# A change to a kernel

A Trainium2 kernel in raw Bass. Each change is traced through the code before it is run; then its result is given, and at the end why.

## The inputs

From the reference program:

~~~python
kernel_name = 'mk_decoder_preln_d1_seqx_r4_d37e57'
~~~

The reference program's inputs, by name, type and shape:

~~~text
x: float32 [4, 1024, 256]
ctx_1024: float32 [4, 77, 256]
L0_attn_time_decay: float32 [64]
L0_attn_time_first: float32 [64]
L0_attn_W_key: float32 [64, 256]
L0_attn_W_value: float32 [64, 256]
L0_attn_W_output: float32 [256, 64]
L0_attn_W_shift: float32 [256, 256]
L0_attn_shift_gate: float32 [256]
L0_attn_ln_w: float32 [256]
L0_attn_ln_b: float32 [256]
L0_xattn_wq: float32 [256, 256]
L0_xattn_bq: float32 [256]
L0_xattn_wk: float32 [256, 256]
L0_xattn_bk: float32 [256]
L0_xattn_wv: float32 [256, 256]
L0_xattn_bv: float32 [256]
L0_xattn_wo: float32 [256, 256]
L0_xattn_bo: float32 [256]
L0_ffn_Wg: float32 [16, 256]
L0_ffn_bg: float32 [16]
L0_ffn_Wgu: float32 [16, 256, 512]
L0_ffn_bgu: float32 [16, 512]
L0_ffn_Wd: float32 [16, 256, 256]
L0_ffn_bd: float32 [16, 256]
~~~

## The kernel

This version passes the check below. Parts that the changes do not touch are left out, as marked.

~~~python
from contextlib import ExitStack
import concourse.bass as bass
from concourse import mybir
ALU = mybir.AluOpType
ACT = mybir.ActivationFunctionType
AX = mybir.AxisListType
F32 = mybir.dt.float32
F16 = mybir.dt.float16
I32 = mybir.dt.int32
U32 = mybir.dt.uint32
ds = bass.ds
P = 128
D = 256
DC = D // P
B, T, KEYS = 4, 1024, 77
NTOK = B * T
# ... lines 17 to 19 left out
S = 64
HEADS, HD = 16, 16
HG = 8
GK = HG * KEYS
NCH = -(-GK // P)
LAST = GK - (NCH - 1) * P
GT = 4
GTOK = GT * P
GROUPS = TILES // GT
NEXP, TOPK, E = 16, 2, 256
# ... lines 30 to 58 left out
C_BQ, C_BK = _cols(DC), _cols(DC)
# ... lines 60 to 63 left out
Q_WK, Q_WV, Q_BV, Q_CTX = 0, DC * D, 2 * DC * D, 2 * DC * D + D
Q_ALL = Q_CTX + DC * B * KEYS
# ... lines 66 to 73 stand in the diff
WEX = 2 * PIECES * PW
# ... lines 75 to 81 stand in the diff
            return ctx.enter_context(nc.sbuf_tensor(name, shape, dt))
        def sem(name):
            return ctx.enter_context(nc.semaphore(name))
        X = sb("X", [P, TILES, D], F32)
# ... lines 86 to 97 stand in the diff
        ON16 = sb("ON16", [P, P], F16)
        BEX = sb("BEX", [P, F + E], F16)
# ... lines 100 to 107 left out
        AR = sb("AR", [P, 9744], F32)
        def ar(at, n, dt=F32):
            v = AR[:, at:at + n]
            return v if dt == F32 else v.bitcast(dt)
# ... lines 112 to 118 left out
        ST = ar(8704, 2 * GTOK).rearrange("p (h t) -> p h t", h=2)
        PB = ar(0, NCH * GTOK).rearrange("p (n t) -> p n t", n=NCH)
# ... lines 121 to 128 stand in the diff
        META = ar(4100, IN * 2).rearrange("p (b w) -> p b w", b=IN)
        CG = ar(1028, 2 * E).rearrange("p (b e) -> p b e", b=2)
        CT = ar(1540, 2 * E).rearrange("p (b e) -> p b e", b=2)
        CU = ar(2052, 2 * E).rearrange("p (b e) -> p b e", b=2)
        CGD = ar(2564, 2 * E).rearrange("p (b e) -> p b e", b=2)
        GH = ar(3076, E, F16).rearrange("p (b c t) -> p b c t", b=2, c=DC)
        GL = ar(3332, E, F16).rearrange("p (b c t) -> p b c t", b=2, c=DC)
# ... lines 136 to 149 left out
        Y01 = w_words[:, 0:TOPK * TILES * D].rearrange("p (i k d) -> p i k d", k=TOPK, i=TILES)
# ... lines 151 to 156 stand in the diff
        SCR = spare(7, 1)[:, F + E:]
# ... lines 158 to 161 left out
        XN = [tiles(ar(0, 16 * D)), tiles(w2[:, 0:16 * D])]
        XNT = [turned(ar(4096, 16 * D)), turned(w2[:, 16 * D:])]
        XST = [halves(ar(4096, 16 * D)), halves(w2[:, 16 * D:])]
        RS = sb("RS", [P, 2, 2, 16], F32)
        MVQ = sb("MVQ", [P, TILES, 2], F32)
        RSQ = sb("RSQ", [P, 2, TILES], F32)
        STAT3 = sb("STAT3", [P, GT, 6], F32)
# ... lines 169 to 175 stand in the diff
        I8 = sb("I8", [P, GT, 8], U32)
# ... lines 177 to 185 left out
        SC = [bank(0), bank(1)]
        MXP = bank(2, 2)
        NUM, DEN = bank(4), bank(5)
        WA, WB = bank(6), bank(7)
        WK = [WA, WB]
        MXB = MXP[:, :].rearrange("p (b n) -> p b n", b=2)
        TRA, SHA, KVA, OUA = [SC[0], SC[1]], [MXB[:, 0], MXB[:, 1]], [NUM, DEN], [WA, WB]
        LGP, UPP, ONP = MXB[:, 0, 320:384], MXB[:, 0, 384:448], MXB[:, 1, 384:448]
        MTP = [MXB[0:2 * HEADS, h, 320:448].bitcast(F16) for h in range(2)]
        GUP, GTP, YP = [MXB[:, 0], MXB[:, 1]], [NUM, DEN], [WA, WB]
# ... lines 196 to 205 stand in the diff
        names += """xq_r t_mm xqT_r q_mm qh_r ql_r mx_mm mx_r mh_s mh_r mt_mm mT_r sc_mm exp_r pv_mm rec_s at_r
            xb_r out_mm x2_r""".split()
# ... lines 208 to 213 left out
        SCT = [s["sct0"], s["sct1"]]
        RINS = [s[f"rin{i}"] for i in range(IN)]
# ... lines 216 to 222 stand in the diff
                      for h in range(2)]
# ... lines 224 to 231 left out
        def _(sp):
            def xload(q):
                sp.dma_start(X[:, 8 * q:8 * q + 8, :], x_t[:, 8 * q:8 * q + 8, :]).then_inc(XIN[q], 16)
            xload(0)
            sp.dma_start(CST[:, :], cst).then_inc(s["cst_in"], 16)
            xload(1)
            xload(2)
# ... lines 239 to 277 stand in the diff
            sp.dma_start(xs_rows[NEXP * CAP:XS_ROWS, :], PAD).then_inc(s["pads0"], 16)
            sp.wait_ge(s["pads0"], 16 * (NEXP // 2 + 1))
            sp.wait_ge(s["pads1"], 16 * (NEXP // 2))
# ... lines 281 to 309 left out
        def _(pool):
            n1 = [0]
            def c1(ins):
                n1[0] += 1
                ins.then_inc(s["consts1"], 1)
            def sel(v, op, base, pattern, cm, fill=0.0):
                pool.wait_ge(s["consts1"], n1[0])
                c1(pool.affine_select(out=v, in_=v, compare_op=op, fill=fill, base=base, pattern=pattern,
                                      channel_multiplier=cm))
# ... lines 319 to 324 left out
            def root(mv, rs, k, scale=1.0, alone=False):
# ... lines 326 to 334 left out
                return pool.tensor_scalar(rs[:, 1], rs[:, 1], -1.0, 0.0, ALU.mult, ALU.add)
# ... lines 336 to 346 stand in the diff
            c1(pool.iota(TOK[:, :], [[P, TILES]], base=0, channel_multiplier=1))
            pool.wait_ge(s["consts1"], n1[0])
# ... lines 349 to 355 left out
            pool.tensor_copy(RUN[:, 0, :], ECAP[:, :]).then_inc(s["consts_ready"], 1)
# ... lines 357 to 374 left out
            def split(n, q):
                pool.wait_ge(s["w_hi"], n + 1).then_inc(s["pool_past"], 1)
                w = W16[:, ds(n, 1), :, :].rearrange("p a v w -> p (a v) w")
                pool.tensor_tensor(w[:, 1], STG[:, q], w[:, 0], ALU.subtract).then_inc(s["w_split"], 1)
# ... lines 379 to 402 stand in the diff
                root(MVQ[:, 8 * u:8 * u + 8], RSQ[:, :, 8 * u:8 * u + 8], 8 + u).then_inc(s["rsq_r"], 1)
            def add_bo(g):
                pool.wait_ge(s["xq_r"], 4 * g + 4)
                for j in range(GT):
                    xt = X[:, ds(g * GT + j, 1), :].rearrange("p a d -> p (a d)")
                    ins = pool.tensor_tensor(xt, xt, CST[:, C_BO:C_BO + D], ALU.add)
# ... lines 409 to 418 left out
            def scatter(g, par):
                pool.wait_ge(s["lo_r"], g + 1).then_inc(s["pool_past"], 1)
                pool.wait_ge(s["slot_r"], g + 1).then_inc(s["pool_past"], 1)
                for j in range(GT):
                    for k in range(TOPK):
                        pool.indirect_dma_start(
                            xs_rows, bass.IndirectOffsetOnAxis(ap=SLOT[:, par, k, j:j + 1], axis=0),
                            RB[:, par, j, :], None, bounds_check=XS_ROWS - 1, oob_is_err=True)\
                            .then_inc(SCT[par], 16)
# ... lines 428 to 443 stand in the diff
                    kcur(b + 1, nextk)
            body(0, 0, 0, False, False, nextk=1)
# ... lines 446 to 450 left out
            body(GROUPS - 1, B - 1, 1, nxt=False)
            body(GROUPS, B, 0, attn=False)
# ... lines 453 to 459 stand in the diff
                pool.indirect_dma_start(
                    y_rows, bass.IndirectOffsetOnAxis(ap=NIX[:, k:k + 1], axis=0), CY[:, k, :], None,
                    bounds_check=TOPK * NTOK - 1, oob_is_err=False).then_inc(YSC[k], 16)
# ... lines 463 to 470 left out
        def _(act):
            act.wait_ge(s["cst_in"], 16)
            act.activation(CST[:, C_GATE:C_GATE + D], CST[:, C_GATE:C_GATE + D], ACT.Tanh, scale=0.5)\
# ... lines 474 to 481 stand in the diff
                act.wait_ge(s["w_scaled"], n + 1).then_inc(s["act_past"], 1)
                act.activation(W16[:, ds(n, 1), 0, :].rearrange("p a w -> p (a w)"), STG[:, q], ACT.Copy)\
                    .then_inc(s["w_hi"], 1)
            def norm_a(p, k, stage, n):
                src = X[:, 16 * p + k, :] if stage == 0 else XN[p][:, k, :]
                act.activation(XN[p][:, k, :], src, ACT.Identity, scale=RS[:, p, 0, n:n + 1],
                               bias=RS[:, p, 1, n:n + 1]).then_inc(s["a_nrm"], 1)
# ... lines 489 to 511 left out
            def wkv_exp(w):
                act.wait_ge(s["a_kv"], w + 1)
                if w:
                    act.wait_ge(s["a_scan"], w)
                act.activation(TW, KVA[0][:, :], ACT.Tanh, scale=0.5, bias=SMALL[:, 5:6]).then_inc(s["a_tanh"], 1)
                act.wait_ge(s["a_tanh"], w + 1)
                act.activation(TW, TW, ACT.Exp, scale=SMALL[:, 4:5], bias=SMALL[:, 4:5]).then_inc(s["a_exp"], 1)
# ... lines 519 to 528 left out
            act.wait_ge(s["kv_bias_ready"], 1)
# ... lines 530 to 539 stand in the diff
                        act.wait_ge(s["t_mm"], 2 * g).then_inc(s["act_past"], 1)
                    if not isinstance(g, int) or g >= 3:
                        act.wait_ge(s["lo_r"], g - 2).then_inc(s["act_past"], 1)
                        act.wait_ge(s["t3_mm"], 2 * (g - 2)).then_inc(s["act_past"], 1)
# ... lines 544 to 546 left out
            def evac_t(g):
                for r in range(2):
                    act.wait_ge(s["t_mm"], 2 * g + r + 1)
                    act.activation(XQT[:, :, 2 * r * P:2 * (r + 1) * P],
                                   WK[r][:, :].rearrange("p (j c t) -> p c j t", j=2, c=DC),
                                   ACT.Copy).then_inc(s["xqT_r"], 1)
# ... lines 553 to 559 stand in the diff
                for h in range(2):
# ... lines 561 to 571 stand in the diff
                for j in range(GT):
                    act.activation(X3[:, j, :], X[:, ds(g * GT + j, 1), :].rearrange("p a d -> p (a d)"),
# ... lines 574 to 591 left out
            def body(g, b, par, out=True, log=True, attn=True, nxt=True):
                first = isinstance(g, int) and g == 0
                if attn:
                    for c in range(NCH):
                        exps(g, 0, c, first)
                        if nxt and c < GT:
# ... lines 598 to 606 stand in the diff
                    for c in range(NCH):
                        exps(g, 1, c)
                if out:
                    norm_3(g - 1)
                    rows_hi(g - 1, 1 - par, b - 1 + par)
                if nxt:
                    evac_q(g + 1, 1 - par)
# ... lines 614 to 622 stand in the diff
                    evac_t3(g - 1)
            act.wait_ge(s["a_kv"], 2)
# ... lines 625 to 633 left out
            with act.Fori(1, B - 1) as b:
                body(b * 2, b, 0)
                body(b * 2 + 1, b, 1)
            body(GROUPS - 2, B - 1, 0)
# ... lines 638 to 643 stand in the diff
            def c_gh(n, q):
# ... lines 645 to 651 left out
                act.activation(CY[:, k], YP[k % 2][:, 0:D], ACT.Copy, scale=1.0 / YS).then_inc(s["cy_r"], 1)
# ... lines 653 to 658 stand in the diff
            for n in range(2, IN):
# ... lines 660 to 675 left out
        def _(pe):
            def turn_a(u, p, k):
# ... lines 678 to 680 left out
                for c in range(DC):
                    mm = pe.transpose(TRA[u % 2][:, c * P:(c + 1) * P], XN[p][:, k, c * P:(c + 1) * P], ID32[:, :])
                mm.then_inc(s["a_turn"], 1)
            def shift(p, turns):
                for n, k in enumerate(ORDER):
# ... lines 686 to 689 left out
                    for c in range(DC):
                        mm = pe.matmul(SHA[n % 2][:, 0:D], XNT[p][:, c, o * P:(o + 1) * P], cst_w(C_WSH, D, c),
# ... lines 692 to 770 left out
            def turn(src, ready, g, mm_sem):
                for r in range(2):
                    pe.wait_ge(ready, 4 * g + 2 * (r + 1))
                    for j in range(2):
                        for c in range(DC):
                            at = (j * DC + c) * P
                            mm = pe.transpose(WK[r][:, at:at + P], src[:, 2 * r + j, c * P:(c + 1) * P], ID32[:, :])
# ... lines 778 to 784 left out
            def s1_q(g):
                pe.wait_ge(s["xqT_r"], 2 * g + 2)
                for m in range(DC):
                    for c in range(DC):
                        mm = pe.matmul(WK[m][:, :], CST[:, C_WQ + c * D + m * P:C_WQ + c * D + (m + 1) * P],
                                       XQT[:, c, :], start=(c == 0), stop=(c == DC - 1))
                    mm.then_inc(s["q_mm"], 1)
            def s1_max(g, par, b, bp):
                for u in range(16):
                    j, m, half = u // 4, u // 2 % 2, u % 2
                    if u == 0:
                        pe.wait_ge(s["qh_r"], 2 * g + 2)
# ... lines 797 to 845 stand in the diff
            def s2_out(g):
                pe.wait_ge(s["at_r"], 2 * g + 2)
                if isinstance(g, int) and g == 0:
                    pe.wait_ge(s["ql_r"], 4)
                else:
                    pe.wait_ge(s["x3T_r"], 2 * g)
                for j in range(GT):
                    for c in range(DC):
                        mm = pe.matmul(WK[j // 2][:, (j % 2) * D:(j % 2 + 1) * D], AT[:, c, j * P:(j + 1) * P],
# ... lines 855 to 861 left out
            def s3_logits(g):
                pe.wait_ge(s["x3T_r"], 2 * g + 2)
                for j in range(GT):
                    for c in range(DC):
                        mm = pe.matmul(LGP[:, j * NEXP:(j + 1) * NEXP], X3T[:, c, j * P:(j + 1) * P],
                                       cst_w(C_WG, NEXP, c), start=(c == 0), stop=(c == DC - 1))
                mm.then_inc(s["lg_mm"], 1)
            def s3_prefix(g):
                pe.wait_ge(s["ms_r"], g + 1)
                ms = MS16[:, :, :].rearrange("p j e -> p (j e)")
                pe.matmul(UPP, UP16[:, :], ms, start=True, stop=True)
# ... lines 873 to 886 stand in the diff
                    s3_prefix(g - 2)
                if attn:
                    s2_pv(g, b, 0)
                if nxt:
                    s1_q(g + 1)
                if attn:
                    if log and nxt:
# ... lines 894 to 900 stand in the diff
                if out:
# ... lines 902 to 920 stand in the diff
            s3_prefix(GROUPS - 1)
            pe.wait_ge(s["c_tabe"], 19)
            pe.wait_ge(s["run_s"], 5 * GROUPS)
            pe.matmul(NUM[:, 0:P], ON16[:, :], DIAG, start=True, stop=True).then_inc(s["c_mm"], 1)
# ... lines 925 to 938 left out
            def c_gu(n, k, t, e):
# ... lines 940 to 947 left out
                for c in range(DC):
                    mm = pe.matmul(GUP[q], XTS[:, k, 2 + c], w_at(e, c * 2 * PW, F), start=False,
# ... lines 950 to 998 left out
        def _(dve):
# ... lines 1000 to 1003 left out
                dve.tensor_copy(SMALL[:, 6:7], WA[:, 401:402]).then_inc(s["kv_bias_ready"], 1)
# ... lines 1005 to 1023 left out
            def biases():
# ... lines 1025 to 1030 left out
                dve.tensor_scalar(br[:, F:F + E], br[:, F:F + E], YS / ONE, None, ALU.mult).then_inc(s["bex_s"], 1)
                dve.wait_ge(s["bex_s"], 1)
                dve.tensor_copy(bx, br).then_inc(s["bex_s"], 1)
                dve.wait_ge(s["bex_s"], 2)
                dve.tensor_tensor(br, br, bx, ALU.subtract).then_inc(s["bex_s"], 1)
# ... lines 1036 to 1038 left out
                dve.tensor_copy(mlo, MK[0:2 * NEXP, 1:2]).then_inc(s["bex_s"], 1)
                dve.wait_ge(s["bex_s"], 4)
                dve.tensor_scalar(br, br, mlo, None, ALU.mult).then_inc(s["bex_s"], 1)
# ... lines 1042 to 1059 stand in the diff
                    for k in range(8 * q, 8 * q + 8):
                        ins = dve.bn_stats(STAT[:, p, k, :], X[:, 16 * p + k, :])
# ... lines 1062 to 1126 left out
            dve.tensor_scalar(gate, gate, -0.5, 0.5, ALU.mult, ALU.add).then_inc(s["wsh_done"], 1)
            dve.wait_ge(s["etf_exp"], 2)
            dve.tensor_scalar(SMALL[:, 2:4], CST[:, C_BK:C_BK + DC], 0.25, None, ALU.mult)
            dve.tensor_scalar(SMALL[:, 4:5], SMALL[:, 1:2], -0.5, None, ALU.mult).then_inc(s["small_ready"], 1)
# ... lines 1131 to 1144 left out
            stats_q(1)
# ... lines 1146 to 1153 stand in the diff
                    dve.wait_ge(s["mx_mm"], 16 * g + (u + 1))
                    dve.tensor_reduce(MX[:, j, m * HG + 4 * half:m * HG + 4 * half + 4],
                                      MXB[:, half, 0:GK // 2].rearrange("p (h k) -> p h k", k=KEYS),
# ... lines 1157 to 1166 stand in the diff
                dve.reciprocal(AT[:, m], DEN[:, :]).then_inc(s["rec_s"], 1)
                dve.wait_ge(s["rec_s"], 2 * g + (m + 1))
                dve.tensor_tensor(AT[:, m], AT[:, m], NUM[:, :], ALU.mult).then_inc(s["at_r"], 1)
# ... lines 1170 to 1215 left out
            def s3_slots(g, par):
# ... lines 1217 to 1231 left out
                for q in range(TOPK):
                    ins = dve.tensor_tensor(MS[:, q], MS[:, q], LG[:, :, :], ALU.mult)
                ins.then_inc(s["sl_s"], 1)
                dve.wait_ge(s["sl_s"], g + 1)
# ... lines 1236 to 1242 stand in the diff
                    s2_x2(g - 1)
                    s3_stats(g - 1)
                if log:
                    s3_slots(g - 2, par)
                if attn:
                    s2_attn(g, 0)
                if nxt:
# ... lines 1250 to 1269 stand in the diff
            s3_logits(GROUPS - 1, 1, B - 1)
            s3_slots(GROUPS - 1, 1)
            dve.wait_ge(s["lo_r"], GROUPS)
            dve.wait_ge(s["pos_s"], GROUPS)
# ... lines 1274 to 1406 left out
    wexp = np.concatenate([by_part(apart(a["L0_ffn_Wgu"])), by_part(a["L0_ffn_Wd"])], 2)
    wexp = wexp.reshape(NEXP, P, PIECES, PW).transpose(0, 2, 1, 3).reshape(NPIECE, P, PW)
# ... lines 1409 to 1419 left out
~~~

## The check

Each version is built for the chip and then run in the instruction-level simulator with its race detector on. The run must end, and the outputs must be finite and agree with the reference within bounds. A version can fail by a data race, a semaphore race, a deadlock, NaN or inf, wrong values, a read of memory that it has not written, or a refusal by the build. The simulator fills memory that was never written with NaN and refuses most reads of bytes that still belong to an earlier tile.

## Change 1, to the kernel above

~~~diff
--- before.py
+++ after.py
@@ -66,8 +66,16 @@
 PW = 512
 PIECES = 3
 NPIECE = NEXP * PIECES
-A_PIECES = 2 * PIECES
-assert A_PIECES + 2 * PIECES * (NTOK // 512 - 1) == NPIECE
+A_EXP = 4
+A_PIECES = A_EXP * PIECES
+B_PIECES = A_PIECES + GROUPS * PIECES
+C_HALF = (B_PIECES + NPIECE) // 2
+PAIRS = HEADS // 2
+PK = 64
+RK = KEYS - PK
+PKW = 2 * PK + 32
+QROWS = 3 * 32 + 4
+KV_DMAS = 2 + 1 + 3 * PAIRS + 2 * GT
 A_ROOTS = 12
 assert DC * F == 2 * PW and DC * E == PW
 W_DOWN, LOW = 2 * 2 * PW, PW
@@ -75,7 +83,6 @@
 def build_decoder(nc, x, cst, kvc, wexp, bexp, out):
     xs_rows = nc.dram_tensor("xs_rows", (XS_ROWS, ROW), F32, kind="Internal").ap()
     y_rows = nc.dram_tensor("y_rows", (TOPK * NTOK, D), F32, kind="Internal").ap()
-    v_flat = nc.dram_tensor("v_flat", (B, HEADS // HG, GK, HD), F32, kind="Internal").ap()
     ctx = ExitStack()
     with ctx:
         def sb(name, shape, dt):
@@ -86,12 +93,12 @@
         W16 = sb("W16", [P, NPIECE, 2, PW], F16)
         CST = sb("CST", [P, C_ALL], F32)
         KRAW = sb("KRAW", [P, 2, DC, B, KEYS], F16)
-        KCUR = sb("KCUR", [P, 2, DC, 2, HG, KEYS], F16)
-        VFLAT = sb("VFLAT", [P, DC, NCH, HD], F32)
-        VCUR = sb("VCUR", [P, DC, NCH, 2, 2, HD], F32)
-        MV = sb("MV", [P, NCH, 2, 2, HD], F32)
+        KCUR = sb("KCUR", [P, 2, DC, HG, KEYS], F16)
+        KS = sb("KS", [P, PAIRS, B, PKW], F16)
+        DMP = sb("DMP", [P, 2, HD], F32)
+        DMR = sb("DMR", [P, GT, 2, HD], F32)
         MK = sb("MK", [P, HG], F16)
-        IND = sb("IND", [2 * HEADS, HEADS * KEYS], F16)
+        MK2 = sb("MK2", [P, 4, 2], F16)
         ID32 = sb("ID32", [P, P], F32)
         ID16 = sb("ID16", [P, P], F16)
         UP16 = sb("UP16", [P, P], F16)
@@ -121,8 +128,8 @@
         XQ = ar(2560, GT * D).rearrange("p (k d) -> p k d", k=GT)
         XQT = ar(3584, DC * GTOK).rearrange("p (c t) -> p c t", c=DC)
         X3, X3T = XQ, XQT
-        QH = ar(4608, DC * GTOK, F16).rearrange("p (b c t) -> p b c t", b=2, c=DC)
-        QL = ar(5632, DC * GTOK, F16).rearrange("p (b c t) -> p b c t", b=2, c=DC)
+        QH = ar(4608, DC * GTOK // 2, F16).rearrange("p (c t) -> p c t", c=DC)
+        QL = ar(5632, DC * GTOK // 2, F16).rearrange("p (c t) -> p c t", c=DC)
         AT = ar(6656, DC * GTOK).rearrange("p (c t) -> p c t", c=DC)
         RB = ar(7680, 2 * GT * ROW).rearrange("p (b k w) -> p b k w", b=2, k=GT)
         XTS = ar(0, IN * D, F16).rearrange("p (b v t) -> p b v t", b=IN, v=4)
@@ -151,6 +158,11 @@
         def spare(e, n):
             return w_words[:, e * WEX // 2:(e + n) * WEX // 2]
         KVC = spare(NEXP - 2, 2)
+        QS = KVC[:, 0:DC * GT * GTOK // 2].bitcast(F16).rearrange("p (m i t) -> p m i t", m=DC, i=GT)
+        VP = KVC[:, 2048:2048 + B * PAIRS * 2 * HD].rearrange("p (b n w) -> p b n w", b=B, n=PAIRS)
+        VR = CST[:, 0:B * DC * P].rearrange("p (b m w) -> p b m w", b=B, m=DC)
+        KM = spare(5, 1)[:, 0:DC * B * PKW].bitcast(F16).rearrange("p (v m b k) -> p v m b k", v=2, m=DC, b=B)
+        PAT = spare(5, 1)[:, DC * B * PKW:DC * B * PKW + PKW // 2].bitcast(F16)
         VSB = spare(6, 1)[0:KEYS, 0:B * D].rearrange("p (b e) -> p b e", b=B)
         KTMP = spare(6, 1)[:, B * D:B * D + B * KEYS]
         BRAW = spare(7, 1)
@@ -169,7 +181,7 @@
         MVA3 = sb("MVA3", [P, GT, 2], F32)
         RS3 = sb("RS3", [P, 2, GT], F32)
         MX = sb("MX", [P, GT, HEADS], F32)
-        MH = sb("MH", [P, GT, 2 * HEADS], F16)
+        MH = sb("MH", [P, GT, HEADS, 2], F16)
         MT = sb("MT", [2 * HEADS, GTOK], F16)
         LG = sb("LG", [P, GT, NEXP], F32)
         M8 = sb("M8", [P, GT, 8], F32)
@@ -196,10 +208,10 @@
         def cst_w(c0, n, c):
             return CST[:, c0 + c * n:c0 + (c + 1) * n]
         names = []
-        names += """cst_in kvc_in bex_in xin0 xin1 xin2 xin3 w_in0 w_in1 v_out v_in sct0 sct1 pads0 pads1 rin0 rin1 rin2 rin3 xts0 xts1 xts2 xts3
+        names += """cst_in kvc_in bex_in xin0 xin1 xin2 xin3 w_in kv_in qs0 qs1 sct0 sct1 pads0 pads1 rin0 rin1 rin2 rin3 xts0 xts1 xts2 xts3
             ysc0 ysc1 ysc2 ysc3 y_in0 y_in1 y_in2 y_in3 y_in4 y_in5 y_in6 y_in7 out_done""".split()
-        names += """consts1 consts_ready ind_ready small_ready gate_tanh etf_exp wsh_ready wsh_done wkv_ready
-            kv_bias_ready k_mm k_hi k_tmp k_ready kcur_r v_mm v_sb vcur_r bex_s bex_ready w_scaled w_hi
+        names += """consts1 consts_ready km_s km_r vr_z small_ready gate_tanh etf_exp wsh_ready wsh_done wkv_ready
+            kv_bias_ready k_mm k_hi k_tmp k_ready kcur_r v_mm v_sb bex_s bex_ready w_scaled w_hi
             w_split""".split()
         names += """a_stat a_aggr a_rs a_nrm a_turn a_ev a_sh a_xg a_xs a_stat2 a_aggr2 a_rs2 a_kv a_tanh a_exp
             a_wkv a_scan a_out a_x1 stq vaq rsq_r root_s""".split()
@@ -216,7 +228,7 @@
         XTIN = [s[f"xts{i}"] for i in range(IN)]
         YSC = [s[f"ysc{i}"] for i in range(IN)]
         XIN = [s[f"xin{i}"] for i in range(4)]
-        WIN = [s["w_in0"], s["w_in1"]]
+        QSIN = [s["qs0"], s["qs1"]]
         YIN = [s[f"y_in{i}"] for i in range(YCH)]
         block = ctx.enter_context(nc.Block())
         HALF_TILES = [[bb * TPB + SHIFT_TILES * h + j for bb in range(2) for j in range(SHIFT_TILES)]
@@ -239,39 +251,61 @@
             xload(3)
             sp.dma_start(KVC[:, 0:Q_ALL], kvc).then_inc(s["kvc_in"], 16)
             sp.dma_start(BRAW[0:2 * NEXP, 0:F + E], bexp).then_inc(s["bex_in"], 16)
-            def wload(e, q, h):
-                if not (isinstance(h, int) and h == 0):
-                    sp.wait_ge(WIN[q], 16 * h)
+            def wload(e):
+                if not (isinstance(e, int) and e == 0):
+                    sp.wait_ge(s["w_in"], 16 * e)
                 sp.dma_start(w_words[:, ds(e * (PIECES * PW), PIECES * PW)].rearrange("p (n w) -> p n w", w=PW),
-                             wexp[ds(e * PIECES, PIECES)].rearrange("n p w -> p n w")).then_inc(WIN[q], 16)
-            for h in range(3):
-                wload(2 * h, 0, h)
-                wload(2 * h + 1, 1, h)
+                             wexp[ds(e * PIECES, PIECES)].rearrange("n p w -> p n w")).then_inc(s["w_in"], 16)
+            for e in range(A_EXP):
+                wload(e)
+            def kv_in(dst, src):
+                sp.dma_start(dst, src).then_inc(s["kv_in"], 16)
+            sp.wait_ge(s["consts_ready"], 1)
             sp.wait_ge(s["v_sb"], B)
-            for b in range(B):
+            for i in range(2):
+                kv_in(VP[PK * i:PK * (i + 1), :, :, HD * i:HD * (i + 1)].rearrange("p b n e -> p (b n) e"),
+                      VSB[0:PK].rearrange("p b (n w) -> p (b n) w", n=PAIRS)[:, :, HD * i:HD * (i + 1)])
+            sp.wait_ge(s["km_r"], 1)
+            kv_in(KS[3 * 32:QROWS].rearrange("p n b k -> p (n b) k"),
+                  PAT[3 * 32:QROWS].unsqueeze(1).broadcast_to([QROWS - 3 * 32, PAIRS * B, PKW]))
+            for m in range(DC):
+                for i in range(GT):
+                    for t, v in enumerate((0, 1, 0)):
+                        kv_in(KS[32 * t:32 * t + 32, m * GT + i].rearrange("p b k -> p (b k)"),
+                              KM[32 * i:32 * i + 32, v, m].rearrange("p b k -> p (b k)"))
+            sp.wait_ge(s["a_kv"], 4)
+            sp.wait_ge(s["vr_z"], 1)
+            for i in range(GT):
+                for h in range(2):
+                    at, col = 32 * i + RK * h, (2 * i + h) * HD
+                    kv_in(VR[at:at + RK].rearrange("p b m w -> p (b m) w")[:, :, col:col + HD],
+                          VSB[PK:KEYS].rearrange("p b (m w) -> p (b m) w", m=DC)[:, :, col:col + HD])
+            sp.wait_ge(s["kv_in"], 16 * KV_DMAS)
+            wload(A_EXP)
+            wload(A_EXP + 1)
+            sp.wait_ge(s["vaq"], 2)
+            sp.wait_ge(s["bex_ready"], 1)
+            def q_stack(g):
                 for m in range(DC):
-                    sp.dma_start(v_flat[b, m].rearrange("(h k) e -> k h e", k=KEYS),
-                                 VSB[:, b, m * P:(m + 1) * P].rearrange("p (h e) -> p h e", h=HG))\
-                        .then_inc(s["v_out"], 16)
-            sp.wait_ge(s["v_out"], 16 * B * DC)
-            def vload(b, first=False):
-                if not first:
-                    sp.wait_ge(s["vcur_r"], b)
+                    sp.wait_ge(s["ql_r"], 2 * g + (m + 1))
+                    if not (isinstance(g, int) and g == 0):
+                        sp.wait_ge(s["sc_mm"], g * (2 * NCH) - (1 - m) * NCH)
+                    for i in range(GT):
+                        for t, q in enumerate((QH, QH, QL)):
+                            sp.dma_start(QS[32 * t:32 * t + 32, m, i], q[32 * i:32 * i + 32, m]).then_inc(QSIN[m], 16)
+                sp.wait_ge(s["mT_r"], g + 1)
                 for m in range(DC):
-                    v = v_flat[ds(b, 1), m].rearrange("a n e -> (a n) e")
-                    sp.dma_start(VFLAT[:, m, 0:NCH - 1, :],
-                                 v[0:(NCH - 1) * P, :].rearrange("(n p) e -> p n e", p=P)).then_inc(s["v_in"], 16)
-                    sp.dma_start(VFLAT[0:LAST, m, NCH - 1, :], v[(NCH - 1) * P:GK, :]).then_inc(s["v_in"], 16)
-            vload(0, True)
-            sp.wait_ge(s["a_kv"], 4)
-            sp.wait_ge(s["vaq"], 2)
-            sp.wait_ge(s["ind_ready"], 1)
-            sp.wait_ge(s["bex_ready"], 1)
-            with sp.Fori(3, NEXP // 2) as h:
-                wload(h * 2, 0, h)
-                wload(h * 2 + 1, 1, h)
-            with sp.Fori(1, B) as b:
-                vload(b)
+                    for i in range(GT):
+                        n = m * GT + i
+                        sp.dma_start(QS[3 * 32:QROWS, m, i], MT[4 * n:4 * n + 4]).then_inc(QSIN[m], 16)
+            q_stack(0)
+            wload(A_EXP + 2)
+            with sp.Fori(1, GROUPS) as g:
+                q_stack(g)
+                wload(g + (A_EXP + 2))
+            sp.wait_ge(s["pv_mm"], 2 * GROUPS)
+            for e in range(A_EXP + 2 + GROUPS, NEXP):
+                wload(e)
             sp.wait_ge(s["c_tab"], 1)
             sp.wait_ge(s["pad_r"], 2)
             pads(sp, 0)
@@ -336,11 +370,13 @@
             c1(pool.memset(MK[:, :], 1.0))
             sel(MK[:, :], ALU.is_ge, 0, [[-HD, HG]], 1)
             sel(MK[:, :], ALU.is_ge, HD - 1, [[HD, HG]], -1)
-            c1(pool.memset(MV[:, :, :, :, :].rearrange("p a b c d -> p (a b c d)"), 1.0))
-            for v in range(2):
-                pat = [[P - 2 * KEYS, NCH], [-KEYS, 2], [0, HD]]
-                sel(MV[:, :, v], ALU.is_ge, 2 * KEYS * v, pat, 1)
-                sel(MV[:, :, v], ALU.is_ge, (KEYS - 1) - 2 * KEYS * v, [[-a, n] for a, n in pat], -1)
+            c1(pool.memset(DMP[:, :, :].rearrange("p a e -> p (a e)"), 1.0))
+            sel(DMP[:, :, :], ALU.is_ge, 0, [[-PK, 2], [0, HD]], 1)
+            sel(DMP[:, :, :], ALU.is_ge, PK - 1, [[PK, 2], [0, HD]], -1)
+            c1(pool.memset(DMR[:, :, :, :].rearrange("p i a e -> p (i a e)"), 1.0))
+            sel(DMR[:, :, :, :], ALU.is_ge, 0, [[-32, GT], [-RK, 2], [0, HD]], 1)
+            sel(DMR[:, :, :, :], ALU.is_ge, RK - 1, [[32, GT], [RK, 2], [0, HD]], -1)
+            c1(pool.memset(VP[:, :, :, :].rearrange("p b n w -> p (b n w)"), 0.0))
             c1(pool.memset(ON16[:, :], 1.0))
             c1(pool.memset(UP16[:, :], 1.0))
             sel(UP16[:, :], ALU.is_gt, 0, [[1, P]], -1)
@@ -379,24 +415,42 @@
             roots_2(1)
             def kcur(b, bp):
                 if not (isinstance(b, int) and b < 2):
-                    pool.wait_ge(s["sc_mm"], (b - 1) * (4 * NCH))
+                    pool.wait_ge(s["mx_mm"], (b - 1) * 32)
                 for m in range(DC):
-                    for v in range(2):
-                        ins = pool.tensor_tensor(
-                            KCUR[:, ds(bp, 1), m, v].rearrange("p a h k -> p (a h) k"),
-                            KRAW[:, v, m, ds(b, 1), :].broadcast_to([P, HG, KEYS]),
-                            MK[:, :].unsqueeze(2).broadcast_to([P, HG, KEYS]), ALU.mult)
+                    ins = pool.tensor_tensor(
+                        KCUR[:, ds(bp, 1), m].rearrange("p a h k -> p (a h) k"),
+                        KRAW[:, 0, m, ds(b, 1), :].broadcast_to([P, HG, KEYS]),
+                        MK[:, :].unsqueeze(2).broadcast_to([P, HG, KEYS]), ALU.mult)
                 ins.then_inc(s["kcur_r"], 1)
-            ind2 = SCR[0:2 * HEADS, 0:HEADS * KEYS // 2].bitcast(F16)
-            for v, base in ((IND[:, :], 0), (ind2, KEYS * HEADS)):
-                c1(pool.memset(v, 1.0))
-                sel(v, ALU.is_ge, base, [[1, HEADS * KEYS]], -KEYS)
-                sel(v, ALU.is_ge, (KEYS - 1) - base, [[-1, HEADS * KEYS]], KEYS)
-            pool.wait_ge(s["consts1"], n1[0])
-            pool.tensor_tensor(IND[:, :], IND[:, :], ind2, ALU.add).then_inc(s["ind_ready"], 1)
+            def km(n, ins):
+                ins.then_inc(s["km_s"], 1)
+                pool.wait_ge(s["km_s"], n)
+            km(1, pool.tensor_tensor(MK2[:, 0:2], MK[:, 0:4].rearrange("p (i a) -> p i a", a=2),
+                                     MK[:, 4:8].rearrange("p (i a) -> p i a", a=2), ALU.add))
+            km(2, pool.tensor_tensor(MK2[:, 2], MK2[:, 0], MK2[:, 1], ALU.add))
+            km(3, pool.memset(PAT, 1.0))
+            km(4, pool.memset(PAT[:, 2 * KEYS:PKW], 0.0))
+            for at, n in ((0, PK), (2 * PK, RK)):
+                pool.affine_select(out=PAT[:, at:at + n], in_=PAT[:, at:at + n], compare_op=ALU.is_ge, fill=0.0,
+                                   base=97, pattern=[[0, n]], channel_multiplier=-1)
+                pool.affine_select(out=PAT[:, at + n:at + 2 * n], in_=PAT[:, at + n:at + 2 * n],
+                                   compare_op=ALU.is_ge, fill=0.0, base=-98, pattern=[[0, n]], channel_multiplier=1)
+            km(5, pool.memset(KM[:, :, :, :, 2 * KEYS:PKW].rearrange("p v m b k -> p (v m b) k"), 0.0))
             pool.wait_ge(s["k_ready"], DC)
             kcur(0, 0)
-            for n in range(A_PIECES):
+            for v in range(2):
+                for m in range(DC):
+                    for at, k0, n in ((0, 0, PK), (2 * PK, PK, RK)):
+                        ins = pool.tensor_tensor(
+                            KM[:, v, m, :, at:at + 2 * n].rearrange("p b (a k) -> p b a k", a=2),
+                            KRAW[:, v, m, :, k0:k0 + n].unsqueeze(2).broadcast_to([P, B, 2, n]),
+                            MK2[:, 2].unsqueeze(1).unsqueeze(3).broadcast_to([P, B, 2, n]), ALU.mult)
+            ins.then_inc(s["km_r"], 1)
+            for n in range(A_PIECES // 2):
+                split(n, n % 2)
+            pool.wait_ge(s["a_kv"], 4)
+            pool.memset(CST[:, 0:B * DC * P], 0.0).then_inc(s["vr_z"], 1)
+            for n in range(A_PIECES // 2, A_PIECES):
                 split(n, n % 2)
             for u in range(4):
                 pool.wait_ge(s["vaq"], u // 2 + 1)
@@ -428,16 +482,15 @@
             def body(g, b, par, out=True, log=True, attn=True, nxt=True, nextk=None):
                 if attn:
                     add_bo(g)
-                if attn and nxt:
-                    for k in range(PIECES):
-                        split(g * (2 * PIECES) + (A_PIECES + k), k % 2)
+                if attn:
+                    for k in range(2):
+                        split(g * PIECES + (A_PIECES + k), (par + k) % 2)
                 if out:
                     root3(g - 1)
                 if log:
                     scatter(g - 2, par)
-                if attn and nxt:
-                    for k in range(PIECES, 2 * PIECES):
-                        split(g * (2 * PIECES) + (A_PIECES + k), k % 2)
+                if attn:
+                    split(g * PIECES + (A_PIECES + 2), par)
                 if out:
                     low_rows(g - 1, 1 - par)
                 if nextk is not None:
@@ -453,7 +506,11 @@
             pool.memset(PAD, 0.0).then_inc(s["pad_r"], 1)
             pool.wait_ge(s["pad_r"], 1)
             pool.memset(PAD[:, D:D + 1], float(FAR)).then_inc(s["pad_r"], 1)
+            for n in range(B_PIECES, C_HALF):
+                split(n, n % 2)
             scatter(GROUPS - 1, 1)
+            for n in range(C_HALF, NPIECE):
+                split(n, n % 2)
             def y_scatter(n, k):
                 pool.wait_ge(s["nix_r"], n + 1).then_inc(s["pool_past"], 1)
                 pool.wait_ge(s["cy_r"], n + 1).then_inc(s["pool_past"], 1)
@@ -474,8 +531,8 @@
                 .then_inc(s["gate_tanh"], 1)
             act.activation(SMALL[:, 0:1], CST[:, C_TD:C_TD + 1], ACT.Exp).then_inc(s["etf_exp"], 1)
             act.activation(SMALL[:, 1:2], CST[:, C_TF:C_TF + 1], ACT.Exp).then_inc(s["etf_exp"], 1)
-            def whi(n, q, e_sem, loaded):
-                act.wait_ge(e_sem, loaded).then_inc(s["act_past"], 1)
+            def whi(n, q, loaded):
+                act.wait_ge(s["w_in"], loaded).then_inc(s["act_past"], 1)
                 if not (isinstance(n, int) and n < 2):
                     act.wait_ge(s["w_split"], n - 1).then_inc(s["act_past"], 1)
                 act.activation(STG[:, q], w_words[:, ds(n * PW, PW)], ACT.Copy, scale=WSC).then_inc(s["w_scaled"], 1)
@@ -530,10 +587,12 @@
             wkv_exp(0)
             stage_2(1, 1)
             wkv_exp(1)
-            wkv_exp(2)
-            for n in range(A_PIECES):
-                whi(n, n % 2, WIN[n // PIECES], 16)
-            wkv_exp(3)
+            for w in range(2, 4):
+                for n in range(3 * w - 6, 3 * w - 3):
+                    whi(n, n % 2, 16 * (n // PIECES + 1))
+                wkv_exp(w)
+            for n in range(6, A_PIECES):
+                whi(n, n % 2, 16 * (n // PIECES + 1))
             def norm_q(g, j, first=False):
                 if j == 0:
                     if not first:
@@ -553,7 +612,9 @@
             def evac_q(g, par):
                 for m in range(DC):
                     act.wait_ge(s["q_mm"], 2 * g + m + 1)
-                    act.activation(QH[:, par, m], WK[m][:, :], ACT.Identity, bias=CST[:, C_BQ + m:C_BQ + m + 1])\
+                    if not (isinstance(g, int) and g == 0):
+                        act.wait_ge(QSIN[m], g * ((3 * GT + GT) * 16))
+                    act.activation(QH[:, m], WK[m][:, :], ACT.Identity, bias=CST[:, C_BQ + m:C_BQ + m + 1])\
                         .then_inc(s["qh_r"], 1)
             def evac_m(g):
                 act.wait_ge(s["mt_mm"], g + 1)
@@ -561,11 +622,10 @@
                     ins = act.activation(MT[:, h * 2 * P:(h + 1) * 2 * P], MTP[h], ACT.Copy)
                 ins.then_inc(s["mT_r"], 1)
             def exps(g, m, c, first=False):
-                rows = P if c < NCH - 1 else LAST
                 act.wait_ge(s["sc_mm"], g * (2 * NCH) + (m * NCH + c + 1))
                 if c == 0 and not first:
                     act.wait_ge(s["pv_mm"], 2 * g + m)
-                act.activation(PB[0:rows, c, :], SC[(m * NCH + c) % 2][0:rows, :], ACT.Exp)\
+                act.activation(PB[:, c, :], SC[(m * NCH + c) % 2][:, :], ACT.Exp)\
                     .then_inc(s["exp_r"], 1)
             def norm_3(g):
                 act.wait_ge(s["rs3_r"], g + 1)
@@ -598,9 +658,9 @@
                             norm_q(g + 1, c)
                 if log:
                     pair_exp(g - 2)
-                if attn and nxt:
-                    for k in range(PIECES):
-                        whi(g * (2 * PIECES) + (A_PIECES + k), k % 2, WIN[0], g * 16 + 32)
+                if attn:
+                    for k in range(2):
+                        whi(g * PIECES + (A_PIECES + k), (par + k) % 2, g * 16 + 16 * (A_EXP + 1))
                 if nxt:
                     evac_t(g + 1)
                 if attn and not nxt:
@@ -614,9 +674,8 @@
                 if attn and nxt:
                     for c in range(NCH):
                         exps(g, 1, c)
-                        if c >= NCH - PIECES:
-                            k = c + 2 * PIECES - NCH
-                            whi(g * (2 * PIECES) + (A_PIECES + k), k % 2, WIN[1], g * 16 + 32)
+                if attn:
+                    whi(g * PIECES + (A_PIECES + 2), par, g * 16 + 16 * (A_EXP + 1))
                 if nxt:
                     evac_m(g + 1)
                 if out:
@@ -638,6 +697,8 @@
             body(GROUPS - 1, B - 1, 1, nxt=False)
             body(GROUPS, B, 0, attn=False, nxt=False)
             pair_exp(GROUPS - 1)
+            for n in range(B_PIECES, C_HALF):
+                whi(n, n % 2, 16 * (n // PIECES + 1))
             def c_tanh(n, q):
                 act.wait_ge(s["cg_r"], n + 1)
                 act.activation(CT[:, q], CG[:, q], ACT.Tanh, scale=ALPHA / 2).then_inc(s["ctanh_r"], 1)
@@ -653,6 +714,8 @@
             act.wait_ge(s["c_tab"], 1)
             act.wait_ge(s["pad_r"], 2)
             pads(act, 1)
+            for n in range(C_HALF, NPIECE):
+                whi(n, n % 2, 16 * (n // PIECES + 1))
             c_tanh(0, 0)
             c_tanh(1, 1)
             c_gh(0, 0)
@@ -797,49 +860,46 @@
                         pe.wait_ge(s["kcur_r"], b + 1)
                     if not (isinstance(g, int) and g == 0 and u < 2):
                         pe.wait_ge(s["mx_r"], 16 * g + (u - 1))
-                    pe.matmul(MXB[:, half, 0:GK // 2], QH[:, par, m, j * P:(j + 1) * P],
-                              KCUR[:, ds(bp, 1), m, 0, 4 * half:4 * half + 4].rearrange("p a h k -> p (a h k)"),
+                    pe.matmul(MXB[:, half, 0:GK // 2], QH[:, m, j * P:(j + 1) * P],
+                              KCUR[:, bp, m, 4 * half:4 * half + 4].rearrange("p h k -> p (h k)"),
                               start=True, stop=True).then_inc(s["mx_mm"], 1)
                     yield
             def s1_mt(g):
                 pe.wait_ge(s["mh_r"], g + 1)
                 for j in range(GT):
-                    mm = pe.transpose(MTP[j // 2][:, j % 2 * P:(j % 2 + 1) * P], MH[:, j, :], ID16[:, :])
+                    mm = pe.transpose(MTP[j // 2][:, j % 2 * P:(j % 2 + 1) * P], MH[:, j].rearrange("p h v -> p (h v)"),
+                                      ID16[:, :])
                 mm.then_inc(s["mt_mm"], 1)
-            def s2_scores(g, par, bp, m, c, units=iter(())):
-                if m == 0 and c == 0:
-                    pe.wait_ge(s["mT_r"], g + 1)
-                    pe.wait_ge(s["ql_r"], 2 * g + 2)
-                rows = P if c < NCH - 1 else LAST
-                if not (isinstance(g, int) and g == 0 and m == 0 and c < 2):
+            def s2_scores(g, b, m, c):
+                if c == 0:
+                    pe.wait_ge(QSIN[m], (3 * GT + GT) * 16 * (g + 1))
+                    if g == 0:
+                        pe.wait_ge(s["kv_in"], 16 * KV_DMAS)
+                if not (g == 0 and m == 0 and c < 2):
                     pe.wait_ge(s["exp_r"], g * (2 * NCH) + (m * NCH + c - 1))
-                o = SC[(m * NCH + c) % 2][0:rows, :]
-                kk = KCUR[:, ds(bp, 1), m].rearrange("p a v h k -> p (a v) (h k)")
-                kh, kl = kk[:, 0, c * P:c * P + rows], kk[:, 1, c * P:c * P + rows]
-                ind = IND[:, m * GK + c * P:m * GK + c * P + rows]
-                pe.matmul(o, ind, MT[:, :], start=True, stop=False)
-                next(units, None)
-                pe.matmul(o, kh, QL[:, par, m], start=False, stop=False)
-                next(units, None)
-                pe.matmul(o, kl, QH[:, par, m], start=False, stop=False)
-                next(units, None)
-                pe.matmul(o, kh, QH[:, par, m], start=False, stop=True).then_inc(s["sc_mm"], 1)
-                next(units, None)
+                o = SC[(m * NCH + c) % 2]
+                if c < GT:
+                    mm = pe.matmul(o[:, :], KS[0:QROWS, m * GT + c, b, 0:P], QS[0:QROWS, m, c], start=True, stop=True)
+                else:
+                    for i in range(GT):
+                        mm = pe.matmul(o[32 * i:32 * i + 32, :], KS[0:QROWS, m * GT + i, b, P:PKW],
+                                       QS[0:QROWS, m, i], start=True, stop=True)
+                mm.then_inc(s["sc_mm"], 1)
             def s2_pv(g, b, m, units=iter(())):
                 pe.wait_ge(s["exp_r"], g * (2 * NCH) + (m + 1) * NCH)
-                if m == 0:
-                    pe.wait_ge(s["vcur_r"], b + 1)
-                if not (isinstance(g, int) and g == 0 and m == 0):
+                if not (g == 0 and m == 0):
                     pe.wait_ge(s["at_r"], 2 * g + m)
-                for o, w in ((NUM, VCUR[:, m]), (DEN, MV)):
-                    for v in range(2):
-                        for j in range(4):
-                            rows = P if j + v < NCH - 1 else LAST
-                            mm = pe.matmul(o[32 * j:32 * j + 32, :],
-                                           w[0:rows, j + v, v].rearrange("p a e -> p (a e)"),
-                                           PB[0:rows, j + v, :], start=(v == 0), stop=(v == 1))
-                        if (o, v) != (DEN, 1):
-                            next(units, None)
+                dmp, dmr = DMP[:, :, :].rearrange("p a e -> p (a e)"), DMR[:, :, :, :].rearrange("p i a e -> p i (a e)")
+                for o, whole, rest in ((NUM, VP[:, b, m * GT:(m + 1) * GT], VR[:, b, m]), (DEN, None, None)):
+                    for j in range(GT):
+                        w = dmp if whole is None else whole[:, j]
+                        mm = pe.matmul(o[32 * j:32 * j + 32, :], w, PB[:, j, :], start=True, stop=False)
+                    next(units, None)
+                    for j in range(GT):
+                        w = dmr[:, j] if rest is None else rest[:, 32 * j:32 * j + 32]
+                        mm = pe.matmul(o[32 * j:32 * j + 32, :], w, PB[:, NCH - 1, :], start=False, stop=True)
+                    if o is NUM:
+                        next(units, None)
                 mm.then_inc(s["pv_mm"], 1)
                 for _ in units:
                     pass
@@ -873,14 +933,19 @@
                 pe.matmul(ONP, ON16[:, :], ms, start=True, stop=True).then_inc(s["px_mm"], 1)
             def body(g, b, par, bp, b1, bp1, out=True, log=True, attn=True, nxt=True):
                 if attn:
-                    for c in range(NCH):
-                        s2_scores(g, par, bp, 0, c)
+                    s2_scores(g, b, 0, 0)
+                    s2_scores(g, b, 0, 1)
                 if log:
                     if not nxt:
                         pe.wait_ge(s["run_s"], 5 * (g - 2))
                     s3_logits(g - 2)
+                if attn:
+                    s2_scores(g, b, 0, 2)
+                    s2_scores(g, b, 0, 3)
                 if out:
                     s2_out(g - 1)
+                if attn:
+                    s2_scores(g, b, 0, 4)
                 if nxt:
                     s1_turn(g + 1)
                 if log:
@@ -894,7 +959,9 @@
                         pe.wait_ge(s["run_s"], 5 * (g - 1))
                     units = s1_max(g + 1, 1 - par, b1, bp1) if nxt else iter(())
                     for c in range(NCH):
-                        s2_scores(g, par, bp, 1, c, units if c >= 1 else iter(()))
+                        s2_scores(g, b, 1, c)
+                        for _ in range(2 if c else 1):
+                            next(units, None)
                     s2_pv(g, b, 1, units)
                 if nxt:
                     s1_mt(g + 1)
@@ -902,19 +969,14 @@
                     s3_turn(g - 1, nxt)
             pe.wait_ge(s["a_x1"], 16)
             pe.wait_ge(s["consts_ready"], 1)
-            pe.wait_ge(s["ind_ready"], 1)
             s1_turn(0)
             s1_q(0)
             for _ in s1_max(0, 0, 0, 0):
                 pass
             s1_mt(0)
-            body(0, 0, 0, 0, 0, 0, False, False)
-            body(1, 0, 1, 0, 1, 1, log=False)
-            with pe.Fori(1, B - 1) as b:
-                body(b * 2, b, 0, b % 2, b, b % 2)
-                body(b * 2 + 1, b, 1, b % 2, b + 1, (b + 1) % 2)
-            body(GROUPS - 2, B - 1, 0, 1, B - 1, 1)
-            body(GROUPS - 1, B - 1, 1, 1, None, None, nxt=False)
+            for g in range(GROUPS):
+                n = (g + 1) // 2
+                body(g, g // 2, g % 2, g // 2 % 2, n, n % 2, out=g >= 1, log=g >= 2, nxt=g + 1 < GROUPS)
             body(GROUPS, None, 0, None, None, None, attn=False, nxt=False)
             pe.wait_ge(s["run_s"], 5 * (GROUPS - 1))
             s3_logits(GROUPS - 1)
@@ -1042,18 +1104,6 @@
                 dve.wait_ge(s["bex_s"], 5)
                 dve.scalar_tensor_tensor(out=bx, in0=bx, scalar=mhi, in1=br, op0=ALU.mult,
                                          op1=ALU.add).then_inc(s["bex_ready"], 1)
-            def vcur(b):
-                dve.wait_ge(s["v_in"], (b + 1) * (32 * DC))
-                for m in range(DC):
-                    for n in range(2):
-                        rows, c0, c1 = (P, 0, NCH - 1) if n == 0 else (LAST, NCH - 1, NCH)
-                        vf = VFLAT[0:rows, m, c0:c1, :]
-                        nn = c1 - c0
-                        ins = dve.tensor_tensor(
-                            VCUR[0:rows, m, c0:c1].rearrange("p n v a e -> p n (v a) e"),
-                            vf.unsqueeze(2).broadcast_to([rows, nn, 4, HD]),
-                            MV[0:rows, c0:c1].rearrange("p n v a e -> p n (v a) e"), ALU.mult)
-                ins.then_inc(s["vcur_r"], 1)
             def stats_1(p):
                 for q in range(2):
                     dve.wait_ge(XIN[2 * p + q], 16)
@@ -1146,8 +1196,8 @@
             def s1_ql(g, par):
                 for m in range(DC):
                     dve.wait_ge(s["qh_r"], 2 * g + m + 1)
-                    dve.scalar_tensor_tensor(out=QL[:, par, m], in0=WK[m][:, :], scalar=CST[:, C_BQ + m:C_BQ + m + 1],
-                                             in1=QH[:, par, m], op0=ALU.add, op1=ALU.subtract).then_inc(s["ql_r"], 1)
+                    dve.scalar_tensor_tensor(out=QL[:, m], in0=WK[m][:, :], scalar=CST[:, C_BQ + m:C_BQ + m + 1],
+                                             in1=QH[:, m], op0=ALU.add, op1=ALU.subtract).then_inc(s["ql_r"], 1)
             def s1_max(g):
                 for u in range(16):
                     j, m, half = u // 4, u // 2 % 2, u % 2
@@ -1157,10 +1207,10 @@
                                       AX.X, ALU.max).then_inc(s["mx_r"], 1)
             def s1_mh(g):
                 dve.wait_ge(s["mx_r"], 16 * g + 16)
-                dve.tensor_scalar(MH[:, :, 0:HEADS], MX[:, :, :], -1.0, None, ALU.mult).then_inc(s["mh_s"], 1)
+                dve.tensor_scalar(MH[:, :, :, 0], MX[:, :, :], -1.0, None, ALU.mult).then_inc(s["mh_s"], 1)
                 dve.wait_ge(s["mh_s"], g + 1)
-                dve.scalar_tensor_tensor(out=MH[:, :, HEADS:2 * HEADS], in0=MX[:, :, :], scalar=-1.0,
-                                         in1=MH[:, :, 0:HEADS], op0=ALU.mult, op1=ALU.subtract)\
+                dve.scalar_tensor_tensor(out=MH[:, :, :, 1], in0=MX[:, :, :], scalar=-1.0,
+                                         in1=MH[:, :, :, 0], op0=ALU.mult, op1=ALU.subtract)\
                     .then_inc(s["mh_r"], 1)
             def s2_attn(g, m):
                 dve.wait_ge(s["pv_mm"], 2 * g + (m + 1))
@@ -1236,7 +1286,7 @@
                 dve.tensor_reduce(SLF[:, :, :], MS[:, :, :, :], AX.X, ALU.add).then_inc(s["slf_s"], 1)
                 dve.wait_ge(s["slf_s"], g + 1)
                 dve.tensor_copy(SLOT[:, par], SLF[:, :, :]).then_inc(s["slot_r"], 1)
-            def body(g, b, par, b1=None, out=True, log=True, attn=True, nxt=True):
+            def body(g, b, par, out=True, log=True, attn=True, nxt=True):
                 if log:
                     s3_logits(g - 2, par, b - 1)
                 if out:
@@ -1250,20 +1300,16 @@
                     s1_ql(g + 1, 1 - par)
                     s1_max(g + 1)
                     s1_mh(g + 1)
-                if b1 is not None:
-                    dve.wait_ge(s["pv_mm"], 2 * g + 2)
-                    vcur(b1)
                 if attn:
                     s2_attn(g, 1)
-            vcur(0)
             s1_ql(0, 0)
             s1_max(0)
             s1_mh(0)
             body(0, 0, 0, out=False, log=False)
-            body(1, 0, 1, 1, log=False)
+            body(1, 0, 1, log=False)
             with dve.Fori(1, B - 1) as b:
                 body(b * 2, b, 0)
-                body(b * 2 + 1, b, 1, b + 1)
+                body(b * 2 + 1, b, 1)
             body(GROUPS - 2, B - 1, 0)
             body(GROUPS - 1, B - 1, 1, nxt=False)
             body(GROUPS, B, 0, attn=False, nxt=False)
~~~

### Trace

1. Hunks in order.
 - Constants: A_PIECES=12, B_PIECES=12+8·3=36, C_HALF=42, PKW=160, QROWS=100, KV_DMAS=35.
 - DRAM `v_flat` goes. KCUR halves; VFLAT, VCUR, MV and IND go; KS, DMP, DMR and MK2 arrive.
 - QH and QL lose their double buffer. QS and VP go into KVC, VR into CST words 0..1023, KM and PAT into spare(5).
 - MH interleaves hi and lo per head.
 - Semaphores: six out (two w_in, two v, ind_ready, vcur_r), seven in (w_in, kv_in, qs0, qs1, km_s, km_r, vr_z).
 - SP: serial `wload`, K/V packing DMAs, `q_stack`.
 - Pool: new masks, KM, VR memset, three splits per group, tail splits.
 - ACT: `whi` redistributed, `evac_q` waits QSIN, `exps` on full rows.
 - PE: new scores and pv, groups unrolled in Python. DVE: vcur removed, MH strided.

2. Space. Removed bytes per partition: 4928 (KCUR half) + 640 + 2560 + 1280 + 2464 = 11872. Added: KS 8·4·160·2 = 10240, DMP 128, DMR 512, MK2 16 = 10896. The total shrinks. KVC has 3072 words: QS takes 2·4·512/2 = 2048 and VP 4·8·32 = 1024, an exact fit. KM takes 1280 words and PAT 80 of spare(5)'s 1536.

3. Does the score algebra hold? KS rows 0-31, 32-63, 64-95 take KM variants `(0, 1, 0)`, and QS takes `(QH, QH, QL)`: Kh·Qh + Kl·Qh + Kh·Ql, the old three terms. Rows 96..99 take `MT[4 * n:4 * n + 4]`. MH is now (head, v), so these rows are heads 2n and 2n+1, hi and lo. PAT keeps rows ≤97 (`base=97`, multiplier −1) for the first head and rows ≥98 for the second. MK2[:,2] sums MK over even and odd heads, the right mask inside a 32-row pair block. The algebra matches.

4. Chunk layout. Columns 0..127 are (a, key<64); 128..153 are (a, 13 keys); 154..159 are zero in both KM and PAT. Chunk 4 writes four 32-row outputs at partitions 0/32/64/96, so `exps` over all 128 rows reads only written PSUM. Padding rows give exp(0)=1. VR is zeroed by the memset before its DMAs, and DMR selects only p−32i−13a in 0..12, so padding adds nothing. VP cells outside the two heads are zero from `pool.memset(VP...)`, with `sp.wait_ge(s["consts_ready"], 1)` before the DMAs.

5. Accumulation bits in pv. Each quadrant of NUM gets `start=True` then `start=False`; quadrants are independent per bank in the Trainium skill's PSUM page (zero region = bank × quadrants written). The interleaved `next(units)` matmuls go to MXB, other banks. Scores are single start/stop matmuls. Bank reuse: score index k waits exp_r ≥ 10g+k−1, so index k−2, the same bank, is evacuated; ten per group keeps parity.

6. kv_in total: 2 (VP) + 1 (PAT) + 2·4·3 = 24 + 4·2 = 8, sum 35. Both waits are for 16·35, the full total, so no partial count is trusted. PE waits at g==0, c==0 before any KS, VP or VR read.

7. w_in: load e waits 16·e, so one load is in flight. Loads: 0-3, 4, 5, 6, then g+6 for g=1..7 = 7..13, then 14, 15. ACT piece 12+3g+k belongs to expert 4+g and waits 16(g+5), correct. The tail: 36..41 after `pair_exp`, 42..47 after `pads`. STG parity is (g+k)%2, equal to n%2.

8. Are overwritten regions free at load time? spare(5): `sp.wait_ge(s["kv_in"], 16 * KV_DMAS)` precedes wload(5). spare(6) (VSB): also after it. spare(7) (BRAW): after bex_ready. spare(14..15): after pv_mm 16, which ends reads of QS and VP.

9. QH single-buffered: can evac_q(g+1) overwrite while group g is in use? It waits QSIN[m] ≥ (g+1)·256, all 16 DMAs of group g, the MT ones included. Those were issued after mT_r g+1, which follows every mx matmul of group g. QL follows through qh_r. evac_m(g+1) runs on ACT after both QSIN waits, so MT's readers are done too.

10. QS reuse: q_stack(g) waits sc_mm ≥ 10g−5 for m=0 and 10g for m=1, the scores of g−1. For g=1 these are 5 and 10. The MT rows come after both. QSIN increments for g+1 cannot start before PE has passed 256(g+1).

11. Removed PE waits: `mT_r` and `ql_r` at the first score. They guarded WK before s2_out(g−1) and MTP before LGP and UPP, which overlap columns 320..447. QSIN[0] ≥ 256(g+1) needs the MT DMAs, which SP issues only after `ql_r` 2g+2 and `mT_r` g+1. The order is kept transitively.

12. Deadlock. In body(g), ACT's evac_q(g+1) needs from SP only group g's stack, which was complete for the scores. q_stack(g+1) waits sc_mm of (g,1), which PE issues without needing it, then mT_r g+2, which ACT produces after exps(g,1). PE body: scores 0,1, logits(g−2), scores 2,3, out(g−1) with at_r 2g from the end of DVE body(g−1), score 4 with exp_r 10g+3. No cycle. Pool's third split needs ACT's third whi, which of the splits needs only an earlier one; root3(g−1), needed by norm_3, is issued before that split.

13. Tail: whi(44) waits w_split 43, Pool's split(42), issued after scatter(7), which needs slot_r 8. DVE's slots for group 7 need `pair_exp(7)`, already past on ACT. It advances.

14. kcur wait: mx_mm ≥ 32(b−1). For b=2 that is 32, groups 0 and 1 done with buffer 0. Scores no longer read KCUR, so mx_mm is the right event.

15. Pool hazards in KM: affine selects touch 0..63, 64..127, 128..140, 141..153, disjoint, after `km(4)`. km(5) and the products are disjoint. MK2 steps wait between each other. km_r is on the last Pool instruction, and each core runs its share in order. All patterns are at most partition plus three dims.

16. VR sits on CST words 0..1023. The memset waits a_kv 4 and SP waits `vr_z`. Which constants lie there (lines 30 to 58) is left out, so later use is undecided.

17. Pieces 42..47 now finish after the last scatter. Whether phase C's PE waits on w_split for all 48 lies in left-out lines; the printed lines show no fault.

18. Phase A: whi(2) waits w_split 1 before wkv_exp(2). Pool's earlier waits (roots_2(1), k_ready) do not rest on wkv_exp(2) in the printed lines. Pool's a_kv 4 wait comes after split(5), and of the splits whi(5) needs only those up to split(3), so wkv_exp(3) is reached.

19. Weighing. No fault follows from the printed lines. The riskiest new access is the single-buffered QH/QL read by stacking DMAs, closed by `act.wait_ge(QSIN[m], g * ((3 * GT + GT) * 16))`. Residual risk is the CST overlay and the late splits. The forecast is a pass.

Verdict before the run: it passes the check (chance of passing: 76 in 100).

### Result

The version passed the check.

## Why change 1 passed

A near version failed with a data race:

~~~text
RaceCondition: Single-core race (core 0)
WRITE(AR) without proper synchronization with prior op READ(AR) that updates qs1 to 32, but this WRITE only waited on qs1 >= 0. The prior op is SDMA packets on HWDGE queue of SP (qSPDynamicHW) engines 0,1,2,3,4,5,6,7,8,9,10,11,12,13,14,15 (#61 on engine 0).
Prior Instruction I-128 :  SP DMACopy out=[dt.float16@W16_set+1617920:[[49152, 32], [1, 512]]] in=[dt.float16@AR_set+9728:[[19488, 32], [1, 512]]] queue=qSPDynamicHW mode=Copy oob_is_err=True cce_op=AluOpType.bypass single_packet=False ant_dge_precooked=False  update:S[qs1]+=16
[cut]
~~~

From that version to this one:

~~~diff
--- before.py
+++ after.py
@@ -613,4 +613,6 @@
                 for m in range(DC):
                     act.wait_ge(s["q_mm"], 2 * g + m + 1)
+                    if not (isinstance(g, int) and g == 0):
+                        act.wait_ge(QSIN[m], g * ((3 * GT + GT) * 16))
                     act.activation(QH[:, m], WK[m][:, :], ACT.Identity, bias=CST[:, C_BQ + m:C_BQ + m + 1])\
                         .then_inc(s["qh_r"], 1)
~~~

The easiest place to break was the loss of the double buffer: `QH[:, par, m]` became `QH[:, m]`, while SP's `q_stack(g)` still copies it by DMA into QS. ACT's `evac_q(g + 1)` rewrites those bytes. The line that keeps this right is `act.wait_ge(QSIN[m], g * ((3 * GT + GT) * 16))`. Per half there are 12 Q copies and 4 MT copies at 16 each, so 256 per group; evac_q(1) waits for 256.

The near version differs only by lacking that wait. Its message names a read at f16 offset 9728 of AR. That is word 4864 = 4608 + 256, so QH, m=1, i=0, partitions 0–31. The destination is partition 32, word 1024 of KVC: t=1. It is the second copy on qs1, hence "updates qs1 to 32". The writer is not named; it is likely ACT's m=1 evacuation, the write to those bytes that lost its wait.

Half 0 has a second guard. ACT runs `exps(g, 0, c)` before `evac_q(g + 1)`, and those follow scores that waited on QSIN[0]. `exps(g, 1, c)` comes after it, so half 1 rests on the wait.

The rule comes from the message: the engine's write must be ordered after the reading DMA's completion, here by a wait on its semaphore. The Trainium skill's DMA page adds that only the full count means that all data landed.

The trace in hindsight. The forecast was right. Step 9 decided it, with the correct line and the count of 256 per group; it did not separate half 0, also ordered through `sc_mm`, from half 1, which needs the wait. Step 12 is false in one clause: it says group g's stack "was complete for the scores" when `evac_q(g+1)` runs. That holds for half 0 only, because the scores that wait on QSIN[1] are issued after `s1_q(g+1)`. Its conclusion of no cycle stands, since half 1's copies do not wait for `evac_q(g+1)`. Steps 16 and 17 left doubts on left-out lines: later use of CST words 0 to 1023, and phase C's waits on w_split. Steps 13 and 18 also lean partly on left-out code. The pass settles these for the simulator's check; no chip run is shown.

To carry over. When a double buffer read by DMA becomes a single buffer, check for each half that the next engine write is ordered after the completion of all the reading DMAs, for example by a wait for their full count, directly or through another engine's wait.
